# A change to a kernel

A Trainium2 kernel in raw Bass. Each change is traced through the code before it is run; then its result is given, and at the end why.

## The inputs

From the reference program:

~~~python
kernel_name = 'mk_gnn_preln_d1_gnn_r32_480b9d'
_drawn_inputs = setup_inputs
def setup_inputs(seed: int=0):
    np.random.seed(seed)
    _w = jnp.asarray
    def _rec_inputs():
        import jax
        import jax.numpy as jnp
        _gk = jax.random.key(seed)
        x = -0.000202 + 1 * jax.random.normal(jax.random.fold_in(_gk, 1), (50000, 128), jnp.float32)
        src = jax.random.randint(jax.random.fold_in(_gk, 2), (50000,), 0, 50000, jnp.int32)
        dst = jax.random.randint(jax.random.fold_in(_gk, 3), (50000,), 0, 50000, jnp.int32)
        _o = jnp.argsort(dst, stable=True)
        src = src[_o]
        dst = dst[_o]
        edge_type_32 = jax.random.randint(jax.random.fold_in(_gk, 12), (50000,), 0, 32, jnp.int32)
        edge_weight1 = jax.random.uniform(jax.random.fold_in(_gk, 13), (50000, 1), jnp.float32, 0.0, 0.999998)
        return (x, src, dst, edge_type_32, edge_weight1)
    x, src, dst, edge_type_32, edge_weight1 = _rec_inputs()
    def _L0_gnn_setup():
        import jax, jax.numpy as jnp
        import numpy as np
        N, E, D, F, R, B = (50000, 50000, 128, 128, 32, 8)
        key = jax.random.key(seed)
        ks = jax.random.split(key, 9)
        h = jax.random.normal(ks[0], (N, D), dtype=jnp.float32)
        src = jax.random.randint(ks[1], (E,), 0, N, dtype=jnp.int32)
        dst = jax.random.randint(ks[2], (E,), 0, N, dtype=jnp.int32)
        etype = jax.random.randint(ks[3], (E,), 0, R, dtype=jnp.int32)
        norm = jax.random.uniform(ks[4], (E, 1), dtype=jnp.float32)
        weight = jax.random.normal(ks[5], (B, D, F), dtype=jnp.float32) * (2.0 / (D + F)) ** 0.5
        w_comp = jax.random.normal(ks[6], (R, B), dtype=jnp.float32) * (2.0 / (R + B)) ** 0.5
        loop_weight = jax.random.normal(ks[7], (D, F), dtype=jnp.float32) * (2.0 / (D + F)) ** 0.5
        h_bias = jnp.zeros((F,), dtype=jnp.float32)
        return {'h': h, 'src': src, 'dst': dst, 'etype': etype, 'norm': norm, 'weight': weight, 'w_comp': w_comp, 'loop_weight': loop_weight, 'h_bias': h_bias}
    _L0_gnn_all = _L0_gnn_setup()
    _L0_gnn_in = {k: v for k, v in _L0_gnn_all.items() if k in ('weight', 'w_comp', 'loop_weight', 'h_bias')}
    del _L0_gnn_all
    return {'x': x, 'src': src, 'dst': dst, 'edge_type_32': edge_type_32, 'edge_weight1': edge_weight1, 'L0_gnn_weight': _L0_gnn_in['weight'], 'L0_gnn_w_comp': _L0_gnn_in['w_comp'], 'L0_gnn_loop_weight': _L0_gnn_in['loop_weight'], 'L0_gnn_h_bias': _L0_gnn_in['h_bias']}
def setup_inputs(seed=0):
    import zlib
    import numpy as np
    out = dict(_drawn_inputs(seed))
    spreads = {'L0_gnn_h_bias': (0.0, 0.1)}
    factors = {}
    for name, (base, spread) in spreads.items():
        noise = np.random.default_rng([zlib.crc32(name.encode()), seed]).standard_normal(out[name].shape)
        drawn = base * np.exp(spread * noise) if base else spread * noise
        out[name] = jnp.asarray(drawn.astype(out[name].dtype))
    for name, factor in factors.items():
        out[name] = (out[name] * factor).astype(out[name].dtype)
    return out
~~~

## The kernel

This version passes the check below. Parts that the changes do not touch are left out, as marked.

~~~python
from contextlib import ExitStack
import numpy as np
import concourse.bass as bass
from concourse import mybir
ALU = mybir.AluOpType
ACT = mybir.ActivationFunctionType
F32 = mybir.dt.float32
BF16 = mybir.dt.bfloat16
F16 = mybir.dt.float16
I32 = mybir.dt.int32
AX_X = mybir.AxisListType.X
P = 128
G = 4
RING = 3
TYPES = 7
EPS = 1e-5
HALVES = 2
FIRST = 8
DV = 2
NRING = 4
XRING = 8
SRING = 6
HRING = 2
HALF = P // 2
SEG_P = 104
AHEAD = 2
X_AT = 2
SEG_AT = 2
REL_AT = 6
STATS_AT = 2
STD_AT = 3
RELU_AT = 4
TURN_AT = 5
SUMS_AT = 6
OUT_AT = 5
MODE_STORE = 40
SPAN = 8
CROWD_STEP = 18
ROW_STEPS = 9
def sweep(eng, count, step, ring=RING, peel=5, first=0):
    for g in range(first, count):
        step(g, g // ring, g % ring)
def hold(eng, passed):
    eng.sem_inc(passed, 1)
def round_before(n, q, k=1, ring=RING):
    return n + (q - k) // ring
def round_after(n, q, ring=RING):
    return n + (q + 1) // ring
def beyond(g, n):
    return isinstance(g, int) and g >= n
def is_before(g, n):
    return isinstance(g, int) and g < n
def tiles_of(edges):
    return -(-edges // (P * G)) * G
def pad_node(nodes):
    return -(-nodes // P) * P
def build_layer(nc, x, src, dst_cols, dst, dst_next, type_rows, norm, dst_far, weight, mix_weight, loop_weight, bias, out):
    N, D = x.shape
    NT = src.shape[1]
    NG = NT // G
    EP = NT * P
    B = weight.shape[0]
    R = mix_weight.shape[0] // G
    F = loop_weight.shape[1]
    NW = -(-N // P)
    LAST = N - (NW - 1) * P
    NGW = -(-NW // G)
    SEG = SEG_P * HALVES
    FRONT = P
    BINS = NGW * G + SPAN
    STEPS = NGW + SUMS_AT
    DST_PAD = pad_node(N)
    NODES = FRONT + EP + P
    DUMMY = NODES + (NW + 1) * P
    ROWS = DUMMY + P
    C = F + 1
    assert D == P and F == P and R * G == P and 2 * G * P <= 1024 and B == 8
    assert SEG_P < FRONT and DST_PAD == NW * P and BINS <= 511 and NG > CROWD_STEP + ROW_STEPS and NGW == NG
    msgs = nc.dram_tensor("msgs", [ROWS, C], F32, kind="Internal").ap()
    mode = nc.dram_tensor("mode", [1, 1], I32, kind="Internal").ap()
    ctx = ExitStack()
    with ctx:
        def sb(name, shape, dt=F32):
            return ctx.enter_context(nc.sbuf_tensor(name, shape, dt))
        def psum(name, shape, dt=F32):
            return ctx.enter_context(nc.psum_tensor(name, shape, dt))
        def sem(name):
            return ctx.enter_context(nc.semaphore(name))
# ... lines 89 to 112 left out
        dst_far_i = sb("dst_far_i", [P, NT], I32)
        half_off = sb("half_off", [P, NGW * G, HALVES])
        crowded = sb("crowded", [P, 1])
        crowded16 = sb("crowded16", [P, 1], F16)
# ... lines 117 to 180 left out
        hT_ps = psum("hT_ps", [P, G, P])
        mix_ps = psum("mix_ps", [P, 512])
        def product(t, base):
            high = base >= B // 2
            return y_ps[(2 * t + (0 if high else 1)) % 5][:, base % (B // 2), :]
        s_iotas = sem("s_iotas")
        passed = {e: sem(f"passed_{e}") for e in ("sp", "pool", "act", "pe", "dve")}
# ... lines 188 to 268 left out
        n_h = sem("n_h")
        n_pick = sem("n_pick")
        n_rel = sem("n_rel")
        n_hT = sem("n_hT")
        n_hT_sb = sem("n_hT_sb")
        n_y = sem("n_y")
        n_res = sem("n_res")
        n_out = [sem(f"n_out{q}") for q in range(NRING)]
        X_WIN = x[0:(NW - 1) * P, :].rearrange("(w p) d -> p w d", p=P)
        OUT_WIN = out[0:(NW - 1) * P, :].rearrange("(w p) d -> p w d", p=P)
        LAST_FULL = NW - 1 - (NGW - 1) * G
        def node_group(g, at):
            return g - at if 0 <= g - at < NGW else None
        def windows_of(k):
            return G if k < NGW - 1 else LAST_FULL + 1
        def x_loads(k):
            return 1 if k < NGW - 1 else 1 + (LAST_FULL > 0)
        block = ctx.enter_context(nc.Block())
        @block.sync
        def _(sp):
            def load_types(c):
                if c >= 2:
                    sp.wait_ge(s_hot, (c - 1) * TYPES)
                groups = min(TYPES, NG - c * TYPES)
                for j in range(G):
                    sp.dma_start(type_bc[R * j:R * j + R, c % 2, 0:groups, :],
                                 type_rows[j:j + 1, c * TYPES:c * TYPES + groups, :].to_broadcast([R, groups, P])
                                 ).then_inc(s_types[c % 2], 16)
# ... lines 297 to 302 left out
            def store_messages(g, n, q):
                sp.wait_ge(s_msg, g * G + G)
                sp.wait_ge(s_dst_col, g + 1)
                sp.dma_start(msgs[FRONT + g * G * P:FRONT + (g + 1) * G * P, :].rearrange("(p t) c -> p (t c)", t=G),
                             msg[:, q, :, :].rearrange("p t c -> p (t c)")).then_inc(s_stored[q], 16)
                if g % TYPES == 0 and (g // TYPES + 1) * TYPES < NG:
                    load_types(g // TYPES + 1)
                if g == 1:
                    load_node_constants()
            def load_node_constants():
                sp.dma_start(w_loop[:, :], loop_weight).then_inc(s_loop, 16)
                sp.dma_start(seg[SEG_P:SEG_P + 1, :, :, :, 0:F].rearrange("p q j c f -> p (q j c) f"),
                             bias.rearrange("(a b f) -> a b f", a=1, b=1).to_broadcast([1, SRING * G * HALVES, F])
                             ).then_inc(s_loop, 16)
                sp.wait_ge(s_consts, 1)
                sp.dma_start(pick[SEG_P:SEG_P + 1, :, :, :, :].rearrange("p r j c n -> p (r j) (c n)"),
                             ones[SEG_P:SEG_P + 1, :].unsqueeze(1).to_broadcast([1, HRING * G, P])).then_inc(s_loop, 16)
                sp.wait_ge(s_front, 1)
                sp.dma_start(msgs[0:FRONT, :], cz[:, :]).then_inc(s_front_st, 16)
            def load_windows(k):
                windows, q = windows_of(k), k % SRING
                if k == 0:
                    sp.wait_ge(s_start, 1)
                    sp.wait_ge(s_front_st, 16)
                last = min(k + AHEAD, NG) - 1
                for g in range(max(0, last - RING + 1) if k == 0 or last == NG - 1 else last, last + 1):
                    sp.wait_ge(s_stored[g % RING], 16 * (g // RING + 1))
                if k >= SRING:
                    sp.wait_ge(n_y, k - SRING + 1)
                _, rows = nc.values_load_multi_w_load_instructions(
                    row_tab[0:1, bass.ds(k * G, windows)], (mybir.EngineType.SP,), min_val=0, max_val=ROWS - SEG,
                    skip_runtime_bounds_check_because="a window's row is clamped to the rows of the edges")
                for j, row in enumerate(rows):
                    sp.dma_start(seg[0:SEG_P, q, j, :, :],
                                 msgs[bass.ds(row, SEG), :].rearrange("(c p) f -> p c f", c=HALVES)
                                 ).then_inc(n_seg[q], 16)
            def store_results(k):
                r = k % NRING
                sp.wait_ge(n_res, k + 1)
                if k < NGW - 1:
                    sp.dma_start(OUT_WIN[:, k * G:(k + 1) * G, :], res[:, r, :, :]).then_inc(n_out[r], 16)
                else:
                    if LAST_FULL:
                        sp.dma_start(OUT_WIN[:, k * G:k * G + LAST_FULL, :], res[:, r, 0:LAST_FULL, :]).then_inc(n_out[r], 16)
                    sp.dma_start(out[(NW - 1) * P:N, :], res[0:LAST, r, LAST_FULL, :]).then_inc(n_out[r], 16)
            for g in range(NGW + OUT_AT):
                if node_group(g, SEG_AT) is not None:
                    load_windows(g - SEG_AT)
                if g < NG:
                    store_messages(g, g // RING, g % RING)
                if g == MODE_STORE:
                    sp.wait_ge(s_mode, 1)
                    sp.dma_start(mode, mode_i[:, :]).then_inc(s_table, 16)
                if node_group(g, OUT_AT) is not None:
                    store_results(g - OUT_AT)
            for r in range(NRING):
                sp.wait_ge(n_out[r], 16 * sum(x_loads(k) for k in range(r, NGW, NRING)))
            sp.wait_ge(s_table, 16)
            compact = sp.value_load(mode, min_val=0, max_val=1)
            with sp.If(compact > 0):
# ... lines 363 to 370 left out
                def load_again(g):
                    for j in range(G):
                        sp.dma_start(seg[0:SEG_P, 0, j, :, :],
                                     msgs[bass.ds(g * (G * P) + (NODES + j * P + HALF - SEG_P), SEG), :].rearrange(
                                         "(c p) f -> p c f", c=HALVES)).then_inc(f_load, 16)
                with sp.Fori(0, NGW - 1) as g:
                    load_again(g)
                    sp.dma_start(xw[:, 0, :, :], x[bass.ds(g * (G * P), G * P), :].rearrange("(j p) d -> p j d", p=P)
# ... lines 379 to 384 left out
                    hold(sp, passed["sp"])
                g = NGW - 1
                load_again(g)
                if LAST_FULL:
                    sp.dma_start(xw[:, 0, 0:LAST_FULL, :], X_WIN[:, g * G:g * G + LAST_FULL, :]).then_inc(f_load, 16)
                sp.dma_start(xw[0:LAST, 0, LAST_FULL, :], x[(NW - 1) * P:N, :]).then_inc(f_load, 16)
                sp.wait_ge(f_res, NGW)
                if LAST_FULL:
                    sp.dma_start(OUT_WIN[:, g * G:g * G + LAST_FULL, :], res[:, 0, 0:LAST_FULL, :]).then_inc(f_out, 16)
                sp.dma_start(out[(NW - 1) * P:N, :], res[0:LAST, 0, LAST_FULL, :]).then_inc(f_out, 16)
                sp.wait_ge(f_out, 16 * (NGW - 1 + x_loads(g)))
        @block.gpsimd
        def _(pool):
# ... lines 398 to 401 left out
            def add_pair(t, r):
                pool.wait_ge(s_z, t + 1)
                nc.gpsimd.tensor_tensor(u[:, r, :], z[:, r, 0, :], z[:, r, 1, :], ALU.add).then_inc(s_u, 1)
            def dst_column(g, n, q):
                if not is_before(g, RING):
                    pool.wait_ge(s_stored[q], n * 16)
                nc.gpsimd.tensor_copy(msg[:, q, :, F:C], dst_c[:, bass.ds(g * G, G)].unsqueeze(2)).then_inc(s_dst_col, 1)
            def gains(g, q):
                if is_before(g, 1):
                    pool.wait_ge(s_norm, 16)
                pool.wait_ge(s_rstd, g + 1)
                if not is_before(g, RING):
                    pool.wait_ge(s_mix, g - (RING - 1))
                nc.gpsimd.tensor_tensor(gain[:, q, :], norm_all[:, bass.ds(g * G, G)], rstd[:, q, :],
                                        ALU.mult).then_inc(s_gain, 1)
            def relative(k):
                r, q, windows = k % NRING, k % SRING, windows_of(k)
                pool.wait_ge(n_seg[q], k // SRING * (16 * G) + 16 * windows)
                if k >= NRING:
                    pool.wait_ge(n_pick, k - (NRING - 1))
                nc.gpsimd.tensor_tensor(rel[:, r, 0:windows, :], seg[0:SEG_P, q, 0:windows, :, F],
                                        half_off[0:SEG_P, k * G:k * G + windows, :],
                                        ALU.subtract).then_inc(n_rel, 1)
            def load_x(k):
                q = k % XRING
                if k >= XRING:
                    pool.wait_ge(n_res, k - XRING + 1)
                if k < NGW - 1:
                    pool.dma_start(xw[:, q, :, :], X_WIN[:, k * G:(k + 1) * G, :]).then_inc(n_x[q], 16)
                else:
                    if LAST_FULL:
                        pool.dma_start(xw[:, q, 0:LAST_FULL, :], X_WIN[:, k * G:k * G + LAST_FULL, :]).then_inc(n_x[q], 16)
                    pool.dma_start(xw[0:LAST, q, LAST_FULL, :], x[(NW - 1) * P:N, :]).then_inc(n_x[q], 16)
            def gathers(g, n, q):
# ... lines 436 to 446 left out
                for j in range(G):
                    if g == 2 and j == G - 1:
                        add_pair(0, 0)
                    if not beyond(g, NG):
                        nc.gpsimd.indirect_dma_start(
                            xg[:, q, j, :], None, x, bass.IndirectOffsetOnAxis(ap=idx[:, q, j:j + 1], axis=0)
                        ).then_inc(s_gather[q * G + j], 16)
                    if j == 2 and 3 <= g < NG + 2:
                        gains(g - 2, (q - 2) % RING)
                    if g == 3 and j < G - 1:
                        add_pair(j + 1, (j + 1) % RING)
                    if 4 <= g < NG + 3:
                        add_pair(g * G + (j - 3 * G), (q * G + j) % RING)
                if 2 <= g < NG + 2:
                    if is_before(g, 3):
                        pool.wait_ge(s_dst_c, 16)
                    dst_column(g - 2, round_before(n, q, 2), (q - 2) % RING)
                if node_group(g, X_AT) is not None:
                    load_x(g - X_AT)
                if node_group(g, REL_AT) is not None:
                    relative(g - REL_AT)
            sweep(pool, NGW + REL_AT, gathers)
            pool.wait_ge(s_table, 16)
            compact = pool.value_load(mode, min_val=0, max_val=1)
# ... lines 471 to 475 left out
                    nc.gpsimd.indirect_dma_start(
                        ccur[:, :], None, msgs, bass.IndirectOffsetOnAxis(ap=cidx[:, :], axis=0)).then_inc(c_cur, 16)
                    pool.wait_ge(c_new, t + 1)
                    hold(pool, passed["pool"])
                    nc.gpsimd.indirect_dma_start(
                        msgs, bass.IndirectOffsetOnAxis(ap=cidx[:, :], axis=0), ccur[:, :], None).then_inc(c_st, 16)
                    pool.wait_ge(c_st, t * 16 + 16)
        @block.scalar
        def _(act):
            def scale_bases(g, q, j):
                t, r = g * G + j, (q * G + j) % RING
                if j == 0:
                    act.wait_ge(s_mix, g + 1)
                if not is_before(g, 1) or j >= RING:
                    act.wait_ge(s_a, g * (2 * G) + 2 * (j - RING + 1))
                act.wait_ge(s_y_high, t + 1)
                nc.scalar.activation(z[:, r, 2, :], product(t, B // 2), ACT.Copy,
                                     scale=mix[:, q, j, B // 2:B // 2 + 1]).then_inc(s_z_high, 1)
                act.wait_ge(s_y, t + 1)
                for b in range(2):
                    ins = nc.scalar.activation(z[:, r, b, :], product(t, b), ACT.Copy, scale=mix[:, q, j, b:b + 1])
                ins.then_inc(s_z, 1)
            def group_means(g, n, q):
                if not is_before(g, RING):
                    act.wait_ge(s_hT, g - (RING - 1))
                    act.wait_ge(s_std, g - (RING - 1))
                    act.wait_ge(s_relu, g * G - (RING - 1) * G)
                for j in range(DV, G):
                    act.wait_ge(s_gather[q * G + j], n * 16 + 16)
                    nc.scalar.activation(h[:, q, j, :], xg[:, q, j, :], ACT.Copy, scale=-1.0 / D,
                                         accum_out=neg_mean[:, q, j:j + 1]).then_inc(s_mean_act, 1)
            def group_squares(g, q):
                for j in range(DV, G):
                    act.wait_ge(s_mean_act, g * (G - DV) + (j - DV + 1))
                    nc.scalar.activation(h[:, q, j, :], xg[:, q, j, :], ACT.Square, bias=neg_mean[:, q, j:j + 1],
                                         accum_out=squares[:, q, j - DV:j - DV + 1]).then_inc(s_squares, 1)
            def window_std(k):
                r = k % NRING
                act.wait_ge(n_mv, k + 1)
                if k >= NRING:
                    act.wait_ge(n_rstd, k - (NRING - 1))
                nc.scalar.activation(nstd[:, r, :], nmv[:, r, :, 1], ACT.Sqrt, bias=eps_col[:, 0:1]).then_inc(n_std, 1)
            def window_relu(k, j):
                r, q, v = k % NRING, k % XRING, k % HRING
                if j == 0:
                    act.wait_ge(n_shift, k + 1)
                    if k >= HRING:
                        act.wait_ge(n_hT, k - (HRING - 1))
                ins = nc.scalar.activation(hw[:, v, j, :], xw[:, q, j, :], ACT.Relu, bias=shift[:, r, j:j + 1],
                                           scale=nrstd[:, r, j:j + 1])
                if j == windows_of(k) - 1:
                    ins.then_inc(n_h, 1)
            def window_hT(k):
                act.wait_ge(n_hT, k + 1)
                if k >= HRING:
                    act.wait_ge(n_y, k - (HRING - 1))
                nc.scalar.activation(hwT[:, k % HRING, :, :], hT_ps[:, :, :], ACT.Copy).then_inc(n_hT_sb, 1)
            def step(g, n, q):
                here = g < NG
                def mixing(j):
                    if 1 <= g <= NG:
                        scale_bases(g - 1, (q - 1) % RING, j)
                def normalised(tiles):
                    for j in tiles:
                        nc.scalar.activation(h[:, q, j, :], xg[:, q, j, :], ACT.Relu,
                                             bias=neg_mean[:, q, j:j + 1]).then_inc(s_relu, 1)
                def window(j):
                    k = node_group(g, RELU_AT)
                    if k is not None and j < windows_of(k):
                        window_relu(k, j)
                mixing(0)
                if here:
                    act.wait_ge(s_mean, g + 1)
                    act.wait_ge(s_squares, (g + 1) * (G - DV))
                    if not is_before(g, RING):
                        act.wait_ge(s_hT, g - (RING - 1))
                    normalised(range(0, G // 2))
                    if not is_before(g, RING):
                        act.wait_ge(s_rstd, g - (RING - 1))
                    nc.scalar.activation(std[:, q, 0:DV], mv[:, q, :, 1], ACT.Sqrt, bias=eps_col[:, 0:1])
                    nc.scalar.activation(std[:, q, DV:G], squares[:, q, :], ACT.Sqrt, bias=eps_col[:, 0:1],
                                         scale=1.0 / D).then_inc(s_std, 1)
                if node_group(g, STD_AT) is not None:
                    window_std(g - STD_AT)
                window(0)
                mixing(1)
                if here:
                    normalised(range(G // 2, G))
                if node_group(g, TURN_AT) is not None:
                    window_hT(g - TURN_AT)
                window(1)
                mixing(2)
                if here:
                    act.wait_ge(s_hT, g + 1)
                    if not is_before(g, RING):
                        act.wait_ge(s_y, g * G - (RING - 1) * G)
                    nc.scalar.activation(hT[:, q, :, :], hT_ps[:, :, :], ACT.Copy).then_inc(s_hT_sb, 1)
                window(2)
                if not beyond(g, NG - 1):
                    group_means(g + 1, round_after(n, q), (q + 1) % RING)
                mixing(3)
                if not beyond(g, NG - 1):
                    group_squares(g + 1, (q + 1) % RING)
                window(3)
            act.dma_start(dst_i[:, :], dst).then_inc(s_dst, 16)
            act.dma_start(next_i[:, :], dst_next).then_inc(s_dst, 16)
            act.dma_start(w_mix[:, :], mix_weight).then_inc(s_weights, 16)
            act.dma_start(w_all[:, :, :], weight.rearrange("b d f -> d b f")).then_inc(s_weights, 16)
            act.wait_ge(s_consts, 1)
            nc.scalar.activation(root[:, :], eps_col[:, :], ACT.Sqrt)
            act.wait_ge(s_limits, 1)
            for k in range(SPAN):
                nc.scalar.activation(signs[:, k, :], dst_f[:, :], ACT.Sign, bias=limits[:, k:k + 1], scale=-1.0,
                                     accum_out=below_sum[:, k:k + 1]).then_inc(s_below, 1)
            group_means(0, 0, 0)
            group_squares(0, 0)
            sweep(act, STEPS, step)
            act.wait_ge(s_table, 16)
            compact = act.value_load(mode, min_val=0, max_val=1)
            with act.If(compact > 0):
                with act.Fori(0, NGW) as g:
                    act.wait_ge(f_mv, g + 1)
                    hold(act, passed["act"])
                    nc.scalar.activation(nstd[:, 0, :], nmv[:, 0, :, 1], ACT.Sqrt, bias=eps_col[:, 0:1]).then_inc(f_std, 1)
                    act.wait_ge(f_shift, g + 1)
                    hold(act, passed["act"])
                    for j in range(G):
                        ins = nc.scalar.activation(hw[:, 0, j, :], xw[:, 0, j, :], ACT.Relu, bias=shift[:, 0, j:j + 1],
                                                   scale=nrstd[:, 0, j:j + 1])
                    ins.then_inc(f_h, 1)
                    act.wait_ge(f_hT, g + 1)
                    hold(act, passed["act"])
                    nc.scalar.activation(hwT[:, 0, :, :], hT_ps[:, :, :], ACT.Copy).then_inc(f_hT_sb, 1)
        @block.tensor
        def _(pe):
            def count_bins(half):
                counts = win_ps[0:1, :, :].rearrange("p b f -> p (b f)")
                pe.wait_ge(s_bins, half + 1)
                for k in range(half * (SPAN // 2), (half + 1) * (SPAN // 2)):
                    nc.tensor.matmul(counts[:, 0:BINS], ones16[:, :], bin_count[:, k, :],
                                     start=k == 0, stop=k == SPAN - 1)
                if half == 1:
                    nc.tensor.matmul(counts[:, BINS:BINS + 1], ones16[:, :], bad16[:, :],
                                     start=True, stop=True).then_inc(s_hist, 1)
            pe.wait_ge(s_weights, 16 * 2)
            def products(g, q, j):
                t = g * G + j
                if t >= 3:
                    pe.wait_ge(s_a, 2 * (t - 2))
                nc.tensor.matmul(y_ps[2 * t % 5][:, :, :], hT[:, q, j, :], w_all[:, B // 2:B, :],
                                 start=True, stop=True).then_inc(s_y_high, 1)
                if t >= 2:
                    pe.wait_ge(s_b, 3 * (t - 1))
                nc.tensor.matmul(y_ps[(2 * t + 1) % 5][:, :, :], hT[:, q, j, :], w_all[:, 0:B // 2, :],
                                 start=True, stop=True).then_inc(s_y, 1)
            def window_transposes(k):
                pe.wait_ge(n_h, k + 1)
                for j in range(windows_of(k)):
                    mm = nc.tensor.transpose(hT_ps[:, j, :], hw[:, k % HRING, j, :], ident[:, :])
                mm.then_inc(n_hT, 1)
            def sums(v, q, windows):
                for j in range(windows):
                    nc.tensor.matmul(win_ps[:, j, :], hwT[:, v, j, :], w_loop[:, :], start=j == 0, stop=False)
                for j in range(windows):
                    for c in range(HALVES):
                        mm = nc.tensor.matmul(win_ps[:, j, :][c * HALF:(c + 1) * HALF],
                                              pick[:, v, j, c, :][0:SEG_P + 1], seg[0:SEG_P + 1, q, j, c, 0:F],
                                              start=False, stop=j == windows - 1)
                return mm
            def window_sums(k):
                if k == 0:
                    pe.wait_ge(s_loop, 16 * 3)
                    pe.wait_ge(s_meta, 1)
                pe.wait_ge(n_hT_sb, k + 1)
                pe.wait_ge(n_pick, k + 1)
                if k > 0:
                    pe.wait_ge(n_res, k)
                sums(k % HRING, k % SRING, windows_of(k)).then_inc(n_y, 1)
            def step(g, n, q):
                def messages(j):
                    if 1 <= g <= NG:
                        if j == 0:
                            pe.wait_ge(s_hT_sb, g)
                        products(g - 1, (q - 1) % RING, j)
                messages(0)
                messages(1)
                if node_group(g, TURN_AT) is not None:
                    window_transposes(g - TURN_AT)
                if node_group(g, SUMS_AT) is not None:
                    window_sums(g - SUMS_AT)
                messages(2)
                if g < NG:
                    pe.wait_ge(s_hot, g + 1)
                    if not is_before(g, 1):
                        pe.wait_ge(s_mix, g)
                    if g == CROWD_STEP:
                        pe.wait_ge(s_crowded, 1)
                        nc.tensor.matmul(mix_ps[0:1, 0:1], ones16[:, :], crowded16[:, :], start=True, stop=True)
                    nc.tensor.matmul(mix_ps[:, P:P + G * B], hotT[:, q, :], w_mix[:, :],
                                     start=True, stop=True).then_inc(s_mix_ps, 1)
                    if is_before(g, 1):
                        count_bins(0)
                    pe.wait_ge(s_relu, g * G + G)
                    if node_group(g, TURN_AT) is not None:
                        pe.wait_ge(n_hT_sb, g - TURN_AT + 1)
                    for j in range(G):
                        mm = nc.tensor.transpose(hT_ps[:, j, :], h[:, q, j, :], ident[:, :])
                    mm.then_inc(s_hT, 1)
                messages(3)
            step(0, 0, 0)
            count_bins(1)
            sweep(pe, STEPS, step, first=1)
            pe.wait_ge(s_table, 16)
            compact = pe.value_load(mode, min_val=0, max_val=1)
            with pe.If(compact > 0):
                pe.wait_ge(n_hT_sb, NGW)
                pe.wait_ge(s_mix, NG)
                pe.wait_ge(n_res, NGW)
                with pe.Fori(0, NT) as t:
                    pe.wait_ge(c_dst, t + 1)
                    nc.tensor.transpose(hT_ps[:, 0, :], cdst[:, :], ident[:, :]).then_inc(c_row, 1)
                    pe.wait_ge(c_step, t * 7 + 1)
                    nc.tensor.matmul(mix_ps[:, 0:F], ceq[:, :], cm[:, 0:F], start=True, stop=True).then_inc(c_sum, 1)
                with pe.Fori(0, NGW) as g:
                    pe.wait_ge(f_h, g + 1)
                    hold(pe, passed["pe"])
                    for j in range(G):
                        mm = nc.tensor.transpose(hT_ps[:, j, :], hw[:, 0, j, :], ident[:, :])
                    mm.then_inc(f_hT, 1)
                    pe.wait_ge(f_hT_sb, g + 1)
                    hold(pe, passed["pe"])
                    pe.wait_ge(f_pick, g + 1)
                    hold(pe, passed["pe"])
                    sums(0, 0, G).then_inc(f_y, 1)
        @block.vector
        def _(dve):
            nc.vector.memset(ones[:, :], 1.0)
            nc.vector.memset(eps_col[:, :], EPS).then_inc(s_consts, 1)
            nc.vector.memset(ones16[:, :], 1.0)
            nc.vector.memset(ones_row[:, :], 1.0)
            dve.wait_ge(s_iotas, 3)
            nc.vector.tensor_copy(iota_n[:, :], iota_i[:, :])
            nc.vector.tensor_copy(part_f[:, :], part_i[:, :])
# ... lines 719 to 740 left out
            def check_order():
                nc.vector.tensor_tensor(falls[:, 0:NT - 1], dst_f[:, 0:NT - 1], dst_f[:, 1:NT], ALU.is_gt)
                nc.vector.tensor_tensor(falls[:, NT - 1:NT], dst_f[:, NT - 1:NT], next_f[:, :],
                                        ALU.is_gt).then_inc(s_step, 1)
                dve.wait_ge(s_step, 7)
                nc.vector.tensor_reduce(bad[:, 0:1], falls[:, :], AX_X, ALU.max).then_inc(s_step, 1)
            def bin_counts(half):
                lo, hi = half * (SPAN // 2), (half + 1) * (SPAN // 2)
                dve.wait_ge(s_below, hi)
                if half == 0:
                    nc.vector.tensor_scalar(in_bin[:, 0:1], below_sum[:, 0:1], 0.5, NT / 2, ALU.mult, ALU.add)
                else:
                    nc.vector.tensor_scalar(bad[:, 1:2], below_sum[:, SPAN - 1:SPAN], NT - 0.5, None,
                                            ALU.is_lt).then_inc(s_step, 1)
# ... lines 755 to 767 left out
            def copy_hist():
                dve.wait_ge(s_hist, 1)
                nc.vector.tensor_copy(hist[:, :], win_ps[0:1, :, :].rearrange("p b f -> p (b f)")[
                    :, 0:BINS + 1]).then_inc(s_meta, 1)
            def row_step(k):
                if k == 0:
                    dve.wait_ge(s_meta, 1)
                    nc.vector.tensor_tensor_scan(upto[:, :], ones_row[:, :], hist[:, 0:BINS], 0.0, ALU.mult,
                                                 ALU.add).then_inc(s_step, 1)
                    nc.vector.tensor_scalar(cap[:, :], win_off[0:1, :], float(G * P * AHEAD - SEG_P - (G - 1) * P), None,
                                            ALU.add).then_inc(s_step, 1)
                    nc.vector.memset(cz[:, 0:F], 0.0)
                    nc.vector.memset(cz[:, F:C], -1.0).then_inc(s_front, 1)
                elif k == 1:
                    dve.wait_ge(s_step, 11)
                    nc.vector.tensor_tensor(start_c[:, :], upto[:, :], cap[:, :], ALU.min).then_inc(s_step, 1)
                    nc.vector.tensor_copy(half_off[:, :, 0], win_off[:, 0:NGW * G])
                    nc.vector.tensor_scalar(half_off[:, :, 1], win_off[:, 0:NGW * G], float(HALF), None, ALU.add)
                elif k == 2:
                    dve.wait_ge(s_step, 12)
# ... lines 788 to 802 left out
                elif k == 7:
                    dve.wait_ge(s_step, 16)
                    nc.vector.tensor_copy(crowded16[:, :], crowded[:, :]).then_inc(s_crowded, 1)
                    nc.vector.tensor_tensor(late[:, :], upto[:, 0:BINS], cap[:, :], ALU.is_gt).then_inc(s_step, 1)
                else:
                    dve.wait_ge(s_step, 17)
                    nc.vector.tensor_reduce(mode_f[:, 3:4], late[:, 0:NW], AX_X, ALU.max).then_inc(s_step, 1)
            def choose_mode():
                dve.wait_ge(s_crowded_sum, 1)
                dve.wait_ge(s_step, 18)
                nc.vector.tensor_tensor(mode_f[:, 1:2], mode_f[:, 0:1], hist[:, BINS:BINS + 1], ALU.add).then_inc(s_step, 1)
                dve.wait_ge(s_step, 19)
                nc.vector.tensor_tensor(mode_f[:, 2:3], mode_f[:, 1:2], mode_f[:, 3:4], ALU.add).then_inc(s_step, 1)
                dve.wait_ge(s_step, 20)
                nc.vector.tensor_scalar(mode_f[:, 1:2], mode_f[:, 2:3], 0.5, None, ALU.is_gt).then_inc(s_step, 1)
                dve.wait_ge(s_step, 21)
                nc.vector.tensor_copy(mode_i[:, :], mode_f[:, 1:2]).then_inc(s_mode, 1)
            def add(acc, t, c, base, first):
                return nc.vector.scalar_tensor_tensor(out=acc, in0=product(t, base), scalar=c[:, base:base + 1],
                                                      in1=first, op0=ALU.mult, op1=ALU.add)
            def sum_high(g, q, j, base):
                r, before = (q * G + j) % RING, g * (3 * G) + 3 * j + (base - 5)
                if base == 5:
                    dve.wait_ge(s_z_high, g * G + j + 1)
                    first = z[:, r, 2, :]
                    if not is_before(g, 1) or j >= RING:
                        dve.wait_ge(s_msg, g * G + j - (RING - 1))
                else:
                    dve.wait_ge(s_b, before)
                    first = sum_b[:, r, :]
                add(sum_b[:, r, :], g * G + j, mix[:, q, j, :], base, first).then_inc(s_b, 1)
            def sum_low(g, q, j, base):
                r, before = (q * G + j) % RING, g * (2 * G) + 2 * j + (base - 2)
                if base == 2:
                    dve.wait_ge(s_u, g * G + j + 1)
                    first = u[:, r, :]
                else:
                    dve.wait_ge(s_b, g * (3 * G) + 3 * j + 3)
                    dve.wait_ge(s_a, before)
                    first = sum_a[:, r, :]
                add(sum_a[:, r, :], g * G + j, mix[:, q, j, :], base, first).then_inc(s_a, 1)
            def message(g, n, q, j):
                r = (q * G + j) % RING
                if j == 0 and not is_before(g, RING):
                    dve.wait_ge(s_stored[q], n * 16)
                dve.wait_ge(s_a, g * (2 * G) + 2 * j + 2)
                nc.vector.tensor_tensor(msg[:, q, j, 0:F], sum_a[:, r, :], sum_b[:, r, :], ALU.add).then_inc(s_msg, 1)
            def tile_slot(g, n, q, j, more):
                now = not is_before(g, 1) and not beyond(g, NG + 1)
                p = g - 1, round_before(n, q), (q - 1) % RING
                b = p if j else (g - 2, round_before(n, q, 2), (q - 2) % RING)
                bj = (j - 1) % G
                past = (1 if j else 2) <= g <= (NG if j else NG + 1)
                an, aq = round_after(n, q), (q + 1) % RING
                if now:
                    sum_high(p[0], p[2], j, 5)
                if past:
                    sum_low(b[0], b[2], bj, 2)
                if now:
                    sum_high(p[0], p[2], j, 6)
                if past:
                    sum_low(b[0], b[2], bj, 3)
                if more:
                    dve.wait_ge(s_gather[aq * G + j], an * 16 + 16)
                    if j == 0 and not is_before(g, RING - 1):
                        dve.wait_ge(s_bn, g * (2 * DV) - (RING - 2) * (2 * DV))
                        dve.wait_ge(s_std, g - (RING - 2))
                        dve.wait_ge(s_relu, g * G - (RING - 2) * G)
                    nc.vector.bn_stats(stats[:, aq, j, :], xg[:, aq, j, :]).then_inc(s_bn, 1)
                if now:
                    sum_high(p[0], p[2], j, 7)
                if more:
                    dve.wait_ge(s_bn, g * (2 * DV) + (2 * DV + 2 * j + 1))
                if past:
                    message(*b, bj)
                if more:
                    nc.vector.bn_aggr(mv[:, aq, j, :], stats[:, aq, j, :]).then_inc(s_bn, 1)
            def one_hot(g, q):
                if not is_before(g, RING):
                    dve.wait_ge(s_mix_ps, g - (RING - 1))
                if g % TYPES == 0:
                    dve.wait_ge(s_types[g // TYPES % 2], 16 * G * (g // TYPES // 2 + 1))
                nc.vector.tensor_scalar(hotT[:, q, :], type_bc[:, g // TYPES % 2, g % TYPES, :], kind_f[:, 0:1], None,
                                        ALU.is_equal).then_inc(s_hot, 1)
            def means(g, q):
                dve.wait_ge(s_bn, g * (2 * DV) + 2 * DV)
                nc.vector.tensor_scalar(neg_mean[:, q, 0:DV], mv[:, q, :, 0], -1.0, None, ALU.mult).then_inc(s_mean, 1)
            def window_stats(k, j):
                if j == 0:
                    dve.wait_ge(n_x[k % XRING], 16 * (k // XRING + x_loads(k)))
                nc.vector.bn_stats(nstats[:, k % NRING, j, :], xw[:, k % XRING, j, :]).then_inc(n_bn, 1)
            def window_means(k):
                r = k % NRING
                dve.wait_ge(n_bn, k * G + windows_of(k))
                for j in range(windows_of(k)):
                    ins = nc.vector.bn_aggr(nmv[:, r, j, :], nstats[:, r, j, :])
                ins.then_inc(n_mv, 1)
            def window_rstd(k):
                r = k % NRING
                dve.wait_ge(n_std, k + 1)
                nc.vector.reciprocal(nrstd[:, r, :], nstd[:, r, :]).then_inc(n_rstd, 1)
            def window_shift(k):
                r = k % NRING
                dve.wait_ge(n_rstd, k + 1)
                nc.vector.scalar_tensor_tensor(out=shift[:, r, :], in0=nmv[:, r, :, 0], scalar=-1.0,
                                               in1=nrstd[:, r, :], op0=ALU.mult, op1=ALU.mult).then_inc(n_shift, 1)
            def one_hot_rows(v, r, windows):
                shape = [SEG_P, windows * HALVES, HALF]
                return nc.vector.tensor_tensor(
                    pick[0:SEG_P, v, 0:windows, :, :].rearrange("p j c n -> p (j c) n"),
                    iota_n[0:SEG_P, 0:HALF].unsqueeze(1).to_broadcast(shape),
                    rel[:, r, 0:windows, :].rearrange("p j c -> p (j c)").unsqueeze(2).to_broadcast(shape),
                    ALU.is_equal)
            def window_rows(k):
                if k >= HRING:
                    dve.wait_ge(n_y, k - (HRING - 1))
                dve.wait_ge(n_rel, k + 1)
                one_hot_rows(k % HRING, k % NRING, windows_of(k)).then_inc(n_pick, 1)
            def results(r, q, windows):
                return nc.vector.scalar_tensor_tensor(out=res[:, r, 0:windows, :], in0=win_ps[:, 0:windows, :], scalar=0.0,
                                                      in1=xw[:, q, 0:windows, :], op0=ALU.max, op1=ALU.add)
            def window_results(k):
                r = k % NRING
                dve.wait_ge(n_y, k + 1)
                if k >= NRING:
                    dve.wait_ge(n_out[r], 16 * (k // NRING))
                results(r, k % XRING, windows_of(k)).then_inc(n_res, 1)
            def step(g, n, q):
                more, here = not beyond(g, NG - 1), not beyond(g, NG)
                def stats_of(j):
                    k = node_group(g, STATS_AT)
                    if k is not None and j < windows_of(k):
                        window_stats(k, j)
                tile_slot(g, n, q, 0, more)
                stats_of(0)
                tile_slot(g, n, q, 1, more)
                stats_of(1)
                if here:
                    dve.wait_ge(s_std, g + 1)
                    if not is_before(g, RING):
                        dve.wait_ge(s_gain, g - (RING - 1))
                    nc.vector.reciprocal(rstd[:, q, :], std[:, q, :]).then_inc(s_rstd, 1)
                if more:
                    means(g + 1, (q + 1) % RING)
                if node_group(g, TURN_AT) is not None:
                    window_rows(g - TURN_AT)
                if node_group(g, SUMS_AT) is not None:
                    window_results(g - SUMS_AT)
                tile_slot(g, n, q, 2, False)
                stats_of(2)
                if here:
                    dve.wait_ge(s_gain, g + 1)
                    dve.wait_ge(s_mix_ps, g + 1)
                    if g == CROWD_STEP:
                        nc.vector.tensor_copy(mode_f[:, 0:1], mix_ps[0:1, 0:1]).then_inc(s_crowded_sum, 1)
                    nc.vector.tensor_tensor(mix[:, q, :, :],
                                            mix_ps[:, P:P + G * B].rearrange("p (t b) -> p t b", t=G),
                                            gain[:, q, :].unsqueeze(2).to_broadcast([P, G, B]),
                                            ALU.mult).then_inc(s_mix, 1)
                if node_group(g, STD_AT) is not None:
                    window_rstd(g - STD_AT)
                tile_slot(g, n, q, 3, False)
                stats_of(3)
                if more:
                    one_hot(g + 1, (q + 1) % RING)
                if node_group(g, STD_AT) is not None:
                    window_shift(g - STD_AT)
                if node_group(g, STATS_AT) is not None:
                    window_means(g - STATS_AT)
                if 0 < g <= ROW_STEPS:
                    row_step(g - 1)
                if g == CROWD_STEP + 1:
                    choose_mode()
            bin_limits()
            check_order()
            bin_counts(0)
            for j in range(DV):
                dve.wait_ge(s_gather[j], 16)
                nc.vector.bn_stats(stats[:, 0, j, :], xg[:, 0, j, :]).then_inc(s_bn, 1)
                dve.wait_ge(s_bn, 2 * j + 1)
                nc.vector.bn_aggr(mv[:, 0, j, :], stats[:, 0, j, :]).then_inc(s_bn, 1)
            one_hot(0, 0)
            means(0, 0)
            bin_counts(1)
            step(0, 0, 0)
            copy_hist()
            sweep(dve, STEPS, step, first=1)
            dve.wait_ge(s_table, 16)
            compact = dve.value_load(mode, min_val=0, max_val=1)
            def again(g, loads):
                dve.wait_ge(f_load, loads)
                hold(dve, passed["dve"])
                for j in range(G):
                    ins = nc.vector.bn_stats(nstats[:, 0, j, :], xw[:, 0, j, :])
                ins.then_inc(f_dve, 1)
                dve.wait_ge(f_dve, g * 4 + 2)
                hold(dve, passed["dve"])
                for j in range(G):
                    ins = nc.vector.bn_aggr(nmv[:, 0, j, :], nstats[:, 0, j, :])
                ins.then_inc(f_mv, 1)
                nc.vector.tensor_tensor(rel[:, 0, :, :], seg[0:SEG_P, 0, :, :, F], coff[0:SEG_P, :, :],
                                        ALU.subtract).then_inc(f_dve, 1)
                dve.wait_ge(f_dve, g * 4 + 3)
                hold(dve, passed["dve"])
                nc.vector.tensor_scalar(coff[:, :, :], coff[:, :, :], float(G * P), None, ALU.add).then_inc(f_dve, 1)
                one_hot_rows(0, 0, G).then_inc(f_pick, 1)
                dve.wait_ge(f_std, g + 1)
                hold(dve, passed["dve"])
                nc.vector.reciprocal(nrstd[:, 0, :], nstd[:, 0, :]).then_inc(f_dve, 1)
                dve.wait_ge(f_dve, g * 4 + 5)
                hold(dve, passed["dve"])
                nc.vector.scalar_tensor_tensor(out=shift[:, 0, :], in0=nmv[:, 0, :, 0], scalar=-1.0,
                                               in1=nrstd[:, 0, :], op0=ALU.mult, op1=ALU.mult).then_inc(f_shift, 1)
                dve.wait_ge(f_y, g + 1)
                hold(dve, passed["dve"])
                results(0, 0, G).then_inc(f_res, 1)
            with dve.If(compact > 0):
                dve.wait_ge(s_front_st, 16)
                nc.vector.tensor_scalar(cz[:, F:C], part_f[:, :], -2.0 * P, None, ALU.add).then_inc(c_own, 1)
                with dve.Fori(0, NW + 3) as w:
                    dve.wait_ge(c_own, w + 1)
                    nc.vector.tensor_scalar(cz[:, F:C], cz[:, F:C], float(P), None, ALU.add).then_inc(c_own, 1)
                    dve.wait_ge(c_own, w + 2)
                    nc.vector.tensor_copy(cc[:, 7:8], cz[:, F:C]).then_inc(c_zero, 1)
                    dve.wait_ge(c_zero_st, w * 16 + 16)
                    hold(dve, passed["dve"])
                with dve.Fori(0, NT) as t:
                    tile_dst = cm[:, F:C]
                    dve.wait_ge(c_load, t * 16 + 16)
                    nc.vector.tensor_scalar(cdst[:, :], ones[:, :], tile_dst, None, ALU.mult).then_inc(c_dst, 1)
                    dve.wait_ge(c_row, t + 1)
                    nc.vector.tensor_scalar(ceq[:, :], hT_ps[:, 0, :], tile_dst, None, ALU.is_equal).then_inc(c_step, 1)
                    nc.vector.tensor_scalar(cc[:, 1:2], tile_dst, N - 0.5, None, ALU.is_gt).then_inc(c_step, 1)
                    nc.vector.scalar_tensor_tensor(out=cc[:, 3:4], in0=part_f[:, :], scalar=float(DUMMY - NODES),
# ... lines 1037 to 1052 left out
                nc.vector.tensor_copy(coff[:, :, :], half_off[:, 0:G, :]).then_inc(f_dve, 1)
                with dve.Fori(0, NGW - 1) as g:
                    again(g, g * (16 * (G + 1)) + 16 * (G + 1))
                again(NGW - 1, (NGW - 1) * (16 * (G + 1)) + 16 * (G + x_loads(NGW - 1)))
def kernel(**inputs):
    import concourse.bacc as bacc
# ... lines 1059 to 1061 left out
    def give(name, a):
        arrays[name] = np.ascontiguousarray(a)
        args.append(nc.dram_tensor(name, arrays[name].shape, mybir.dt.from_np(arrays[name].dtype),
                                   kind="ExternalInput").ap())
    N = inputs["x"].shape[0]
    tiles = tiles_of(inputs["src"].shape[0])
    def edge_row(name, pad):
        a = inputs[name].reshape(-1)
        rows = np.full((P * tiles,), pad, a.dtype)
        rows[0:a.shape[0]] = a
        return rows
    def group_cols(name, pad):
        return edge_row(name, pad).reshape(tiles // G, P, G).transpose(1, 0, 2).reshape(P, tiles)
# ... lines 1075 to 1080 left out
    R, B = w_comp.shape
# ... lines 1082 to 1096 left out
    args.append(nc.dram_tensor("out", inputs["x"].shape, F32, kind="ExternalOutput").ap())
# ... lines 1098 to 1101 left out
~~~

## The check

Each version is built for the chip and then run in the instruction-level simulator with its race detector on. The run must end, and the outputs must be finite and agree with the reference within bounds. A version can fail by a data race, a semaphore race, a deadlock, NaN or inf, wrong values, a read of memory that it has not written, or a refusal by the build. The simulator fills memory that was never written with NaN and refuses most reads of bytes that still belong to an earlier tile.

## Change 1, to the kernel above

~~~diff
--- before.py
+++ after.py
@@ -558,25 +558,33 @@
                 if node_group(g, STD_AT) is not None:
                     window_std(g - STD_AT)
                 window(0)
+                if not here:
+                    window(1)
                 mixing(1)
                 if here:
                     normalised(range(G // 2, G))
+                else:
+                    window(2)
+                    window(3)
                 if node_group(g, TURN_AT) is not None:
                     window_hT(g - TURN_AT)
-                window(1)
+                if here:
+                    window(1)
                 mixing(2)
                 if here:
                     act.wait_ge(s_hT, g + 1)
                     if not is_before(g, RING):
                         act.wait_ge(s_y, g * G - (RING - 1) * G)
                     nc.scalar.activation(hT[:, q, :, :], hT_ps[:, :, :], ACT.Copy).then_inc(s_hT_sb, 1)
-                window(2)
+                if here:
+                    window(2)
                 if not beyond(g, NG - 1):
                     group_means(g + 1, round_after(n, q), (q + 1) % RING)
                 mixing(3)
                 if not beyond(g, NG - 1):
                     group_squares(g + 1, (q + 1) % RING)
-                window(3)
+                if here:
+                    window(3)
             act.dma_start(dst_i[:, :], dst).then_inc(s_dst, 16)
             act.dma_start(next_i[:, :], dst_next).then_inc(s_dst, 16)
             act.dma_start(w_mix[:, :], mix_weight).then_inc(s_weights, 16)
@@ -630,6 +638,8 @@
                                  start=True, stop=True).then_inc(s_y, 1)
             def window_transposes(k):
                 pe.wait_ge(n_h, k + 1)
+                if k >= 1:
+                    pe.wait_ge(n_hT_sb, k)
                 for j in range(windows_of(k)):
                     mm = nc.tensor.transpose(hT_ps[:, j, :], hw[:, k % HRING, j, :], ident[:, :])
                 mm.then_inc(n_hT, 1)
@@ -944,10 +954,13 @@
                     nc.vector.reciprocal(rstd[:, q, :], std[:, q, :]).then_inc(s_rstd, 1)
                 if more:
                     means(g + 1, (q + 1) % RING)
-                if node_group(g, TURN_AT) is not None:
+                late_rows = g - TURN_AT >= NGW - AHEAD
+                if node_group(g, TURN_AT) is not None and not late_rows:
                     window_rows(g - TURN_AT)
                 if node_group(g, SUMS_AT) is not None:
                     window_results(g - SUMS_AT)
+                if node_group(g, TURN_AT) is not None and late_rows:
+                    window_rows(g - TURN_AT)
                 tile_slot(g, n, q, 2, False)
                 stats_of(2)
                 if here:
~~~

### Trace

1. The hunks in order.
- ACT `step`: for steps with `here` false, `window(1)` moves ahead of `mixing(1)`, and `window(2)` and `window(3)` move ahead of `window_hT`. Touched: hw, xw, shift, nrstd, n_h, and n_h's order against n_hT_sb and the reads of hT_ps.
- PE `window_transposes`: new `pe.wait_ge(n_hT_sb, k)` for k >= 1, on every step.
- DVE `step`: for late k, `window_rows` comes after `window_results`. Touched: pick, rel, win_ps, res, n_pick, n_res.

2. Constants. N = 50000 gives NW = 391, LAST = 80, NGW = 98. Edges 50000 give NT = 392 and NG = 98. STEPS = 104, LAST_FULL = 390 - 388 = 2, and windows_of(97) = 3. `here` is g < 98, so the ACT reordering acts in g = 98..103. RELU_AT = 4 gives k = 94..97 at g = 98..101. `late_rows` is g - 5 >= 96, so with a valid group it holds at g = 101 (k = 96) and g = 102 (k = 97). Small g gives a negative left side, hence false.

3. Does every window run exactly once? With `here` true, the order is window(0), mixing(1), normalised, window_hT, window(1), mixing(2), window(2), mixing(3), window(3), as before. With it false, the order is window(0), window(1), mixing(1), window(2), window(3), window_hT. Each j occurs once. At k = 97 the filter `j < windows_of(k)` drops j = 3, and j = 2 carries `ins.then_inc(n_h, 1)`. So n_h still counts 98 in total.

4. What order did the old layout supply for hT_ps? At ACT step g, `window_hT(g-5)` read hT_ps before the last window of k = g-4 raised n_h. PE's `window_transposes(k)`, which waits for n_h >= k+1, was therefore behind the copy of k-1. In the tail that is gone: at g = 98, n_h reaches 95 (k = 94) before `window_hT(93)` reads hT_ps. Could PE step 99, with n_h >= 95 met, overwrite hT_ps under that copy, since both use one bank? The new wait at k = 94 is n_hT_sb >= 94. window_hT(93) makes the count 94 on completion of the copy itself. The overwrite therefore follows the read, and the PE/ACT bank meeting is excluded too. For k = 97 at PE step 102, the wait is n_hT_sb >= 97, raised by window_hT(96) at ACT step 101. The count is exact, not one short.

5. Does anything else write or read hT_ps between? The message transposes write it at g < 98, after `pe.wait_ge(n_hT_sb, g - TURN_AT + 1)`; at g = 97 that is 93. ACT reads it into hT and raises s_hT_sb to 98. PE step 98 runs `messages(0)` first, with `s_hT_sb >= 98`, before window_transposes(93). That order is untouched. From step 99 only window groups use the bank, covered by step 4.

6. Can the new PE wait deadlock in the early steps? First trip: k = 1 at PE step 6 waits for n_hT_sb >= 1, from ACT step 5. That copy needs n_hT >= 1, from PE step 5. PE step 6 has already passed `s_hT_sb >= 6`, which ACT raises in step 5 after window_hT(0), so the new wait is already met. Middle: k = 50 at PE step 55 needs 50, from ACT step 54 ahead of the hT copy that made s_hT_sb 55. The wait adds no blocking there.

7. And in the tail? k = 93 at PE step 98 needs n_hT_sb 93, from ACT step 97. k = 94 needs 94: window_hT(93) at ACT step 98 waits for n_hT >= 94 (PE step 98) and n_y >= 92 (window_sums(91), PE step 97). PE step 98 needs n_h >= 94, from ACT step 97. Mixing in ACT step 98 needs products of PE step 98; messages(0), messages(1) and the transposes come in order there, and messages(2), (3) follow without waiting on ACT's window_hT directly. Before window_hT(93) ACT runs only mixing(0) and mixing(1), whose products precede the transposes. k = 97 at PE 102: window_hT(96) at ACT 101 needs n_hT 97 from PE 101 and n_y 95 from PE 101's predecessor step 100. Every arrow goes to an earlier step or an earlier position, so no cycle appears.

8. Do the moved relu windows read or overwrite something live? Only j = 0 waits, and its position is unchanged: at k = 94, n_shift >= 95 (DVE step 97) and n_hT >= 93, so transposes(92), the last reader of hw slot 0, is complete. At k = 97, n_hT >= 96 covers transposes(95) for slot 1. Shift and nrstd for all j are written before n_shift. Their ring reuse goes through n_std(k), which ACT issues at step k+3, while relu(k-4) sits in step k. xw is released by n_res, behind n_y and n_h. Running the windows earlier only moves these reads forward. window_hT's own hwT guard, n_y >= k-1, is in the function.

9. DVE: does results-before-rows starve PE? At g = 101, window_results(95) waits for n_y >= 96. window_sums(95) at PE step 101 needs n_pick >= 96, from window_rows(95) at DVE step 100, where g - 5 = 95 is not late. It also needs n_hT_sb >= 96 (ACT step 100) and n_res >= 95 (DVE step 100). PE must first pass transposes(96): n_h >= 97 from ACT step 100, whose shift(96) comes from DVE step 99. All are earlier.
At g = 102, window_results(96) needs sums(96), which needs n_pick >= 97; window_rows(96) gave that at the end of g = 101. At g = 103, results(97) needs n_pick 98, given at g = 102. The rows stay one step ahead, so the boundary closes.

10. Does Pool or SP wait on a delayed n_pick or n_res in a loop? relative(96) and relative(97) wait for n_pick >= 93 and 94, from rows already done by DVE step 98. window_rows(96) needs n_rel 97, which hangs on seg loads; load_windows(97) needs n_y >= 92 only. window_results(95) needs n_out[3] >= 16*23, whose latest store is k = 91, SP step 96, behind n_res 92. load_x(97) needs n_res >= 90. No return edge to the moved rows exists.

11. Are pick, rel and win_ps still ordered? window_rows(k) waits for n_y >= k-1, so sums(k-2), the last reader of pick[k%2], is complete. rel slot k%4 is protected by `pool.wait_ge(n_pick, k - 3)`. PE rewrites win_ps only after `n_res >= k`, while results read after n_y. Swapping two independent DVE instructions changes none of these: one writes pick, the other writes res.

12. Semaphore order: n_h, n_hT_sb, n_pick and n_res each still have one incrementing engine with ascending k, so each threshold names one event. The new wait has plain integer k through `sweep`. The compact branch waits on final counts 98 and 98, which are still reached. Parts of load_windows, gathers and row_step are left out; none of the moved lines lies there.

13. Weighing. No operand, shape or memory size changes. The riskiest new access is the PE overwrite of hT_ps in steps 99..102 now that n_h precedes the copy, and `pe.wait_ge(n_hT_sb, k)` closes it with the exact count. The deadlock candidate in the DVE swap closes because rows(k) still complete a step before sums(k) are awaited. The forecast is a pass.

Verdict before the run: it passes the check (chance of passing: 95 in 100).

### Result

The version passed the check. It also gave the right result on a Trainium2 chip.

## Why change 1 passed

A near version failed with a data race:

~~~text
PsumBankConflict: PSUM bank conflict (core 0): PE WRITE(hT_ps) and the earlier Activation READ(hT_ps) both use PSUM bank 6, partitions 0-31, and nothing orders them: the earlier instruction is Activation instruction #2831 and engine PE is only synchronized with Activation instructions through #2830.
Prior Instruction I-13051 : ACT Activation wait:S[n_y]>=92 out=[dt.float32@hwT_set+512:[[1024, 128], [1, 512]]] in=[dt.float32@hT_ps_set:[[512, 128], [1, 512]], 0, 1, 0] func=ActivationFunctionType.Copy  update:S[n_hT_sb]++1
[cut]
~~~

From that version to this one:

~~~diff
--- before.py
+++ after.py
@@ -639,4 +639,6 @@
             def window_transposes(k):
                 pe.wait_ge(n_h, k + 1)
+                if k >= 1:
+                    pe.wait_ge(n_hT_sb, k)
                 for j in range(windows_of(k)):
                     mm = nc.tensor.transpose(hT_ps[:, j, :], hw[:, k % HRING, j, :], ident[:, :])
~~~

The weak place is `hT_ps`, which ACT's `window_hT` reads and PE's `window_transposes` overwrites. Before the change, `window_hT(g - TURN_AT)` came ahead of the last `window(j)` of group g-4, which raises `n_h`. `pe.wait_ge(n_h, k + 1)` therefore also ordered the earlier copy. For steps 98 to 101 the change raises `n_h` first, so that cover is gone.

The near version, which differs only by lacking the new wait, shows this. Its message names an ACT copy with `wait:S[n_y]>=92`. In `window_hT` that is k - 1 = 92, so k = 93 at ACT step 98. PE was synchronized only through #2830, one short of the copy #2831. #2830 is likely the last relu of group 94, and the PE write likely the transposes of group 94.

With `pe.wait_ge(n_hT_sb, k)`, group 94 waits for 94, the value the copy of group 93 posts on completion. The rule is that a read and an overwrite of one PSUM bank by two engines must be ordered. The message applies it, and the Trainium skill's PSUM page states it for one bank and quadrant.

The wait closes no cycle: group k needs only the copy of k-1, one step earlier. The passing kernel had `window_hT` before the last window instead. The near version on a chip: not run.

The trace in hindsight. The forecast was right, and step 4 decided it: it asked whether PE step 99 could overwrite `hT_ps` under the copy of group 93, which is the pair the near version's message fits.

Step 7 is false in "Before window_hT(93) ACT runs only mixing(0) and mixing(1)". ACT also runs `window_std(95)` and all four windows of group 94 there; their waits are met from earlier steps, so the conclusion stands.

Step 10 is false in "load_windows(97) needs n_y >= 92 only". It also waits on `s_stored` for message groups 95, 96 and 97, which do not depend on the moved rows.

The pass settles, for the simulator, the deadlock doubts of steps 6, 7 and 9. Step 12 is false in "Parts of load_windows, gathers and row_step are left out": `load_windows` is printed whole, and only `gathers` and `row_step` of those three have lines left out. The step set the left-out parts aside without resting on them, so its conclusion stands.

To carry over. When a semaphore increment moves ahead of a PSUM read on the same engine, check whether another engine's wait on that semaphore was also what kept its overwrite behind the read; if so, the overwrite needs another order behind the read, such as a wait on the read's own completion count.
